# A change to a kernel

A Trainium2 kernel in raw Bass. Each change is traced through the code before it is run; then its result is given, and at the end why.

## The kernel

This version passes the check below. Parts that the changes do not touch are left out, as marked.

~~~python
from contextlib import ExitStack
import concourse.bass as bass
from concourse import mybir
F32 = mybir.dt.float32
BF16 = mybir.dt.bfloat16
I32 = mybir.dt.int32
ALU = mybir.AluOpType
ACT = mybir.ActivationFunctionType
AX = mybir.AxisListType
P = 128
T = 8192
NT = T // P
NB = 32
E = 8
C = 128
HID = 512
SL = 256
NX0 = 2 * T // SL + E - 1
NX1 = 2 * T // SL
CAP = 2048
QSLOT = [0, 0, 1, 1, 0, 2]
KSLOT = [0, 1, 0, 1, 2, 0]
NEG = -1.0e30
NH = NB * 16
KS = 12
NF = 3
MOE_AFTER = 9
def view(ap, off, dims):
    return bass.AP(tensor=ap.tensor, offset=ap.offset + off, ap=[list(ap.ap[0])] + [list(d) for d in dims])
def bcast(ap, axis, n):
    v = ap.unsqueeze(axis)
    shape = list(v.shape)
    shape[axis] = n
    return v.to_broadcast(shape)
class Order:
    def __init__(self, engine, sem):
        self.engine, self.sem, self.n = engine, sem, 0
    def mark(self, instruction):
        instruction.then_inc(self.sem, 1)
        self.n += 1
        return self.n
    def wait(self, n=None):
        self.engine.wait_ge(self.sem, self.n if n is None else n)
# ... lines 44 to 47 left out
def split_steps(n):
    b, h = n // 16, n % 16
    return [(b + 2, x, h - 3 * x) for x in range(4) if b + 2 < NB and 0 <= h - 3 * x <= 6]
def post_step(n):
    b, k = (n - 21) // 16, (n - 21) % 16
    return (b, k) if 0 <= b < NB and k < 12 else (None, None)
def stack_counts(b):
    before = range(b % 2, b + 1, 2)
    return (sum(192 if x > MOE_AFTER + 1 else 288 for x in before), sum(96 if x > MOE_AFTER + 1 else 0 for x in before))
def final_starts():
    starts, f = {}, 0
    for b in range(MOE_AFTER + 1, NB):
        for g in (0, 2):
            if f <= max(MOE_AFTER, b - 2):
                starts[f] = 8 * b + g
                f += 1
    for k in range(f, NB):
        starts[k] = 8 * NB + 2 + k - f
    return starts
FINAL = final_starts()
def final_steps(t):
    return [(f, t - FINAL[f]) for f in range(NB) if 1 <= t - FINAL[f] <= 6]
def barrier(e, s, upto):
    e.drain().then_inc(s.bar, 1)
    e.wait_ge(s.bar, upto)
def memory(nc, ctx, a, out):
    m = Mem()
    def sbx(stack, name, shape, dt=F32):
        return stack.enter_context(nc.sbuf_tensor("s_" + name, shape, dt))
    def sb(name, shape, dt=F32):
        return sbx(ctx, name, shape, dt)
    m.a = a
    m.PS = [ctx.enter_context(nc.psum_tensor(f"ps{k}", [P, 512], F32)) for k in range(8)]
    m.xd0 = nc.dram_tensor("xd0", (NX0 * SL, C), F32, kind="Internal").ap()
    m.yd0 = nc.dram_tensor("yd0", (NX0 * SL, C), F32, kind="Internal").ap()
    m.xd1 = nc.dram_tensor("xd1", (NX1 * SL + 2 * T, C), F32, kind="Internal").ap()
    m.yd1 = nc.dram_tensor("yd1", (NX1 * SL, C), F32, kind="Internal").ap()
    m.x1d = nc.dram_tensor("x1d", (T, C), F32, kind="Internal").ap().rearrange("(i p) c -> p i c", p=P)
# ... lines 86 to 99 left out
    m.scl = sb("scl", [P, 2])
# ... lines 101 to 112 left out
    def routing(stack, nm, mem=None):
        r = Mem()
        r.O = sbx(stack, nm + "O", [P, 2, NT, E])
        r.O2 = r.O[:].rearrange("p k i e -> p (k i) e")
        r.low = sbx(stack, nm + "low", [P, P])
        r.ones = sbx(stack, nm + "ones", [P, P])
        SA, TS = mem if mem else (sbx(stack, nm + x, [P, 2 * NT, E]) for x in ("SA", "TS"))
        r.SA, r.TS = SA[:, :, :], TS[:, :, :]
        r.pos = sbx(stack, nm + "pos", [P, 2 * NT])
        r.sf = sbx(stack, nm + "sf", [P, 2 * NT])
        r.base = sbx(stack, nm + "base", [P, 4, E])
        return r
# ... lines 125 to 136 left out
    m.r0.sc = m.SC
    fs.close()
    m.K6 = [[sb(f"K6{k}{h}", [P, 8, 512], BF16) for h in range(2)] for k in range(2)]
    m.PQ = [sb(f"PQ{k}", [P, 2, 3, 512], BF16) for k in range(2)]
    m.Q6 = [sb("Q60", [P, 8, 512], BF16)]
# ... lines 142 to 157 left out
    es.close()
    at = ExitStack()
    m.Q6.append(sbx(at, "Q61", [P, 8, 512], BF16))
    m.VM = [sbx(at, f"VM{k}", [P, 2 * 1024 + 64]) for k in range(2)]
    m.S1 = [sbx(at, f"S1{k}", [P, 384]) for k in range(5)]
    m.PP = [sbx(at, f"PP{k}", [P, 384]) for k in range(3)]
    m.YT = sbx(at, "YT", [P, 256])
    m.XB = sbx(at, "XB", [P, 2, C])
    m.YG = sbx(at, "YG", [P, 2, 2, C])
# ... lines 167 to 174 left out
    taken = [0]
    def from_rs(shape, dt=F32):
        n = shape[0] * (shape[1] if len(shape) == 2 else 1)
        w = n if dt == F32 else n // 2
        v = rs_words[:, taken[0]:taken[0] + w]
        taken[0] += w
        if dt != F32:
            v = v.bitcast(dt)
        return v.rearrange("p (a b) -> p a b", a=shape[0]) if len(shape) == 2 else v
    m.W1 = from_rs([3, P])
    m.OW = from_rs([2, P])
    m.OB = from_rs([C])
    m.BC = from_rs([64])
    m.MQ = from_rs([2, P], BF16)
    m.AUG = from_rs([16, P], BF16)
    m.MVt = [from_rs([256], BF16) for k in range(2)]
# ... lines 191 to 198 left out
    m.Q7 = [m.Q6[0][:].rearrange("p g n -> p (g n)")[:, 2048 * k:2048 * k + 2048].rearrange("p (g n) -> p g n", g=8)
            for k in range(2)]
    m.PR = [m.PQ[k][:].rearrange("p a b n -> p (a b n)")[:, 0:2304].rearrange("p (a n) -> p a n", a=3)
            for k in range(2)]
    bt = ExitStack()
    m.VN = [sbx(bt, f"VN{k}", [P, 4 * 2 * 576 + 64]) for k in range(2)]
    m.PX = [sbx(bt, f"PX{k}", [P, 512]) for k in range(3)]
    m.YC = sbx(bt, "YC", [P, 512])
    m.small1 = sbx(bt, "small1", [P, 2 * NT])
    m.mx = sbx(bt, "mx", [P, NT])
    m.r1 = routing(bt, "r1", [m.SS[:, 8 + 8 * k:16 + 8 * k, :].rearrange("p a (i e) -> p (a i) e", e=E) for k in range(2)])
    m.r1.sc = m.LG
    bt.close()
    xn_words = m.XN[:].rearrange("p i c -> p (i c)")
    def carver():
        used = [0]
        def carve(shape):
            n = 1
            for d in shape:
                n *= d
            v = xn_words[:, used[0]:used[0] + n]
            used[0] += n
            return v.rearrange("p (a b) -> p a b", a=shape[0]) if len(shape) == 2 else v
        return carve
# ... lines 223 to 239 left out
def semaphores(nc, ctx):
    s = Sems()
    def sem(name):
        return ctx.enter_context(nc.semaphore(name))
    s.bar = sem("barrier")
    s.v_seq, s.p_seq, s.a_seq = sem("v_seq"), sem("p_seq"), sem("a_seq")
    s.const, s.upb, s.sw, s.zero, s.w0, s.c1, s.bb = (sem("l_" + n) for n in ("const", "upb", "sw", "zero", "w0", "c1", "bb"))
# ... lines 247 to 260 left out
    s.vproj, s.vm, s.sc1, s.ev1, s.mask, s.sc2, s.prod, s.pv, s.yt = (sem(n) for n in (
        "vproj", "vm", "sc1", "ev1", "mask", "sc2", "prod", "pv", "yt"))
# ... lines 263 to 267 left out
    s.z1, s.kwin, s.vwin, s.kq, s.khi, s.kres, s.kmid, s.klo = (sem(n) for n in (
        "z1", "kwin", "vwin", "kq", "khi", "kres", "kmid", "klo"))
    s.su = [sem(f"l_su{k}") for k in range(2)]
    s.sq = [sem(f"l_sq{k}") for k in range(2)]
    s.scl_a, s.scl, s.val, s.vn, s.max, s.maxv, s.neg, s.mturn, s.mvt = (sem(n) for n in (
        "scl_a", "scl", "val", "vn", "max", "maxv", "neg", "mturn", "mvt"))
    s.sc, s.ex, s.wv, s.yc, s.rec, s.bc, s.yn, s.o1, s.given = (sem(n) for n in (
        "sc", "ex", "wv", "yc", "rec", "bc", "yn", "o1", "given"))
    s.zg = [sem(f"l_zg{k}") for k in range(NF)]
    s.zx = [sem(f"l_zx{k}") for k in range(NF)]
    s.out = [sem(f"l_out{k}") for k in range(NF)]
# ... lines 279 to 294 left out
def stack_queries(e, m, sem, b):
    k = b % 2
    for p_ in range(6):
        e.dma_start(m.Q7[k][16 * p_:16 * p_ + 16, :, :],
                    m.PR[k][:, QSLOT[p_]:QSLOT[p_] + 1, 0:256]).then_inc(sem, 16)
def stack_second(e, m, s, b):
# ... lines 301 to 305 left out
    else:
        e.wait_ge(s.sc, 8 * (b - 1))
    if b <= MOE_AFTER + 1:
        stack_queries(e, m, s.su[k], b)
# ... lines 310 to 313 left out
def expert_rows(e, m, s, x, n):
    X, Y = s.X[n], s.Y[n]
    def load(i):
        if i >= x.NXB:
            e.wait_ge(s.turn, x.base + i - x.NXB + 1)
        e.dma_start(x.X[i % x.NXB][:], x.xr[i]).then_inc(X[i % x.NXB], 16)
    def store(i):
        e.wait_ge(s.y, x.base + i + 1)
        e.dma_start(x.yr[i], x.Y[i % 2][:]).then_inc(Y[i % 2], 16)
# ... lines 323 to 332 left out
def sync_program(e, m, s):
# ... lines 334 to 338 left out
    e.dma_start(m.sbu[:], a["sb_up"].rearrange("(p j) -> p j", j=4)).then_inc(s.sw, 16)
    e.dma_start(m.sbd[:], a["sb_down"].partition_broadcast(P)).then_inc(s.sw, 16)
    e.wait_ge(s.zero_ready, 1)
    for k in range(8):
# ... lines 343 to 358 left out
    for n in range(NH + 20):
# ... lines 360 to 362 left out
        if n == 16 * 24:
            e.wait_ge(s.norm, 30)
            e.wait_ge(s.x1d[0], 16 * 11)
            e.wait_ge(s.x1d[1], 16 * 10)
            for d, src in ((m.W1, a["w1a"].rearrange("c (m n) -> c m n", m=3)),
                           (m.OW[0:64], a["o_w"].rearrange("(g p) n -> p g n", g=2)),
                           (m.OB, a["o_b"].partition_broadcast(P)), (m.BC, a["c_bc"]),
                           (m.MQ, a["c_mq"].bitcast(BF16).rearrange("p (h n) -> p h n", h=2)),
                           (m.AUG, a["c_aug"].bitcast(BF16).rearrange("p (h n) -> p h n", h=16)),
                           (m.MVt[0][0:64, :], a["c_mv"].bitcast(BF16)), (m.MVt[1][0:64, :], a["c_mv"].bitcast(BF16))):
                e.dma_start(d, src).then_inc(s.c1, 16)
        pb, k = post_step(n)
        if k == 4:
# ... lines 376 to 409 left out
def scatter_tile(e, m, xd, sem, i):
    for k in range(2):
        e.indirect_dma_start(out=xd, out_offset=bass.IndirectOffsetOnAxis(ap=m.slots[:, k, i:i + 1], axis=0),
                             in_=m.XN[:, i, :], in_offset=None).then_inc(sem, 16)
# ... lines 414 to 417 left out
    def load(i):
        k = i % x.NWB
        if i >= x.NWB:
            e.wait_ge(s.edown, i - x.NWB + 1)
        for h, src in ((0, up), (1, down)):
            e.indirect_dma_start(out=x.W[k][:, h, :], out_offset=None, in_=src,
                                 in_offset=bass.IndirectOffsetOnAxis(ap=m.idxw[:, i:i + 1], axis=0)).then_inc(s.W[0][k], 16)
        if i >= 5:
            e.wait_ge(s.y, i - 4)
        e.indirect_dma_start(out=m.DBt[i % 5][:], out_offset=None, in_=a["down_b"],
                             in_offset=bass.IndirectOffsetOnAxis(ap=m.idxb[:, i:i + 1], axis=0)).then_inc(s.W[0][k], 16)
# ... lines 429 to 432 left out
    src, dst = m.XT[:], m.XK.rearrange("p q n -> p (q n)")
# ... lines 434 to 444 left out
def gpsimd_program(e, m, s):
# ... lines 446 to 462 left out
    for n in range(NH + 20):
# ... lines 464 to 470 left out
        if n == 16 * 24:
# ... lines 472 to 474 left out
            for x in (m.XK, m.XV, m.MS[0][0], m.MS[0][1], m.MS[1][0], m.MS[1][1]):
                e.memset(x, 0.0).then_inc(s.z1, 1)
        if n < NH:
            for sb, x, k in split_steps(n):
# ... lines 479 to 486 left out
        pb, k = post_step(n)
# ... lines 488 to 501 left out
    barrier(e, s, 19)
    for k in range(2):
        e.memset(m.VN[k][:], 0.0).then_inc(s.z1, 1)
        e.wait_ge(s.z1, 7 + 2 * k)
        for q in range(8):
            i = e.memset(view(m.VN[k][:], q * 576 + 64, [[73, 8], [1, 1]]), 1.0)
        i.then_inc(s.z1, 1)
    for t in range(8 * NB + 12):
        b, g = t // 8, t % 8
        if g == 0 and MOE_AFTER + 1 <= b < NB - 1:
            e.wait_ge(s.kmid, b + 2)
            e.wait_ge(s.klo, b + 2)
            e.wait_ge(s.sc, 8 * b)
            stack_queries(e, m, s.sq[(b + 1) % 2], b + 1)
        if g < 2 and b + 3 < NB:
# ... lines 517 to 533 left out
def route_act(e, m, s, r, layer):
    for k in range(2):
        bank = m.PS[7 if layer == 0 else 6]
        e.wait_ge(s.cnt, 2 * layer + k + 1)
        e.wait_ge(s.wgt, layer + 1)
        e.copy(r.TS[:, k * NT:(k + 1) * NT, :].rearrange("p i e -> p (i e)"), bank[:]).then_inc(s.cnt_sb, 1)
        yield
def route_consts(e, m, s, r):
    e.dma_start(r.low[:], m.a["c_low"]).then_inc(s.const, 16)
    e.dma_start(r.ones[:], m.a["c_ones"]).then_inc(s.const, 16)
def split_act(e, m, s, i, k):
# ... lines 545 to 547 left out
    if k == 3:
        if b < 2:
            e.wait_ge(s.rq_v, i + 1)
        else:
            e.wait_ge(s.rq_p, i - 7)
            e.wait_ge(s.st[b % 2], 288 * (b // 2))
        e.copy(out, rq[:]).then_inc(s.hi, 1)
    if k == 5:
        if b >= 2 and x < 2:
            e.wait_ge(s.sub_p, 2 * (b - 2) + x + 1)
        else:
            e.wait_ge(s.sub_v, sub_v_count(i))
        e.copy(out, rq[:]).then_inc(s.mid, 1)
def sub_v_count(i):
    b, x = i // 4, i % 4
    return i + 1 if b < 2 else 8 + 2 * (b - 2) + x - 1
def value_copy(e, m, s, b):
    dst = view(m.VM[b % 2][:], 0, [[512, 4], [72, 8], [1, 8]])
    src = m.PS[6][:, 0:256].rearrange("p (g h d) -> p g h d", g=4, h=8)
    e.wait_ge(s.vproj, b + 1)
    e.wait_ge(s.zvm, 2)
    if b >= 2:
        e.wait_ge(s.pv, 16 * (b - 1))
    e.copy(dst, src).then_inc(s.vm, 1)
def value_windows(e, m, s, b, step):
    src, dst = m.XT[:], m.XV.rearrange("p q n -> p (q n)")
    if step == 0:
        e.wait_ge(s.z1, 6)
        e.wait_ge(s.xt, 17 + b)
        if b >= 1:
            e.wait_ge(s.val, b)
        e.copy(view(dst, 0, [[128, 4], [1, 64]]), view(src, b * 256, [[0, 4], [4, 64]]))
    for q in (0, 1) if step == 0 else (2, 3):
        lo, n = max(64 * q - 8, 0), 20 - 2 * (q in (0, 3))
        o = 128 * q + 64 + (6 if q == 0 else 0)
        i = e.copy(view(dst, o, [[3, n], [1, 3]]), view(src, b * 256 + lo + 1, [[4, n], [1, 3]]))
        if q == 3:
            i.then_inc(s.vwin, 1)
def split_second_act(e, m, s, b, step):
    k = b % 2
    if step == 0:
        e.wait_ge(s.kq, b + 1)
        if b < 2:
            e.wait_ge(s.st[k], 288 * (NB // 2))
        else:
            su, sq = stack_counts(b - 2)
            e.wait_ge(s.su[k], su)
            if sq:
                e.wait_ge(s.sq[k], sq)
        bank = m.PS[6 if b < 2 else 5]
        e.copy(m.PR[k][:, 0, 256:768], bank[:]).then_inc(s.khi, 1)
        e.copy(m.PR[k][:, 0, 0:256], m.PS[7][:, 0:256]).then_inc(s.khi, 1)
    if step == 2:
        e.wait_ge(s.kres, 2 * b + 2)
        e.copy(m.PR[k][:, 1, :], m.R1).then_inc(s.kmid, 1)
def value_pad(e, m, s, b):
    dst = view(m.VN[b % 2][:], 0, [[576, 8], [80, 8], [1, 8]])
    src = m.PS[6][:].rearrange("p (g h d) -> p g h d", g=8, h=8)
    e.wait_ge(s.val, b + 1)
    e.wait_ge(s.z1, 8 + 2 * (b % 2))
    if b >= 2:
        e.wait_ge(s.wv, 8 * (b - 1))
    e.copy(dst, src).then_inc(s.vn, 1)
def maximum_copy(e, m, s, b):
    e.wait_ge(s.mturn, b + 1)
    if b >= 2:
        e.wait_ge(s.sc, 8 * (b - 1))
    e.copy(m.MVt[b % 2][64:128, :], m.PS[7][64:128, 256:384].bitcast(BF16)).then_inc(s.mvt, 1)
def expert_act(e, m, s, x, n, func, bias):
    if n == 0:
# ... lines 618 to 620 left out
    def load(i):
        if n == 1 and i % 8 == 0:
            w = i // 8
            if w >= 2:
                e.wait_ge(s.edown, x.base + 8 * (w - 1))
            e.dma_start(x.W[w % 2][:, 0, :], m.a["w1"][w]).then_inc(s.W[1][w % 2], 16)
            e.dma_start(x.W[w % 2][:, 1, :], m.a["w2"][w].rearrange("(p j) n -> p (j n)", j=4)).then_inc(s.W[1][w % 2], 16)
# ... lines 628 to 636 left out
def scalar_program(e, m, s):
    a = m.a
    for dst, src in ((m.ident[:], a["c_ident"]), (m.small[:], a["c_small"]), (m.wgA[:, 0, :], a["g0"]),
                     (m.wgA[:, 1, :], a["g1"]), (m.bias8[:], a["bias"].partition_broadcast(P)),
                     (m.scl[:], a["us"].partition_broadcast(P))):
        e.dma_start(dst, src).then_inc(s.const, 16)
    e.wait_ge(s.const, 96)
    e.copy(m.identb[:], m.ident[:])
    e.dma_start(m.upb[:], a["up_b"].rearrange("e (p j) -> p e j", j=4)).then_inc(s.upb, 16)
    for g in range(16):
        e.wait_ge(s.xpose, g + 1)
        e.copy(m.XT[:, g * 512:g * 512 + 512], m.PS[g % 2][:]).then_inc(s.xt, 1)
    e.wait_ge(s.gate, 1)
    e.activation(m.SC[:], m.SC[:], ACT.Exp, scale=-1.0).then_inc(s.gate_exp, 1)
    e.wait_ge(s.sw, 64)
    for g in range(16):
# ... lines 653 to 671 left out
    for n in range(NH + 20):
        b, h = n // 16, n % 16
        if n < NH:
            e.wait_ge(s.sc1, n + 1)
            if n >= 5:
                e.wait_ge(s.prod, n - 4)
            e.mul(m.S1[n % 5][:], m.PS[n % 2][:, 0:384], 1.0 / 64.0).then_inc(s.ev1, 1)
        if 6 <= n < NH + 6 and (n - 6) % 16 == 15:
            yb = (n - 6) // 16
            e.wait_ge(s.pv, 16 * yb + 16)
            if yb >= 1:
                e.wait_ge(s.oproj, yb)
            e.copy(m.YT[:], m.PS[4][:, 0:256]).then_inc(s.yt, 1)
        pb, k = post_step(n)
        if k == 2:
            e.wait_ge(s.u, pb + 1)
            if pb >= 1:
                e.wait_ge(s.gated, pb)
            e.activation(m.EX[:], m.U[:], ACT.Tanh, scale=0.5).then_inc(s.tanh, 1)
        if k == 9:
            e.wait_ge(s.xpose, 17 + pb)
            e.copy(m.XT[:, pb * 256:pb * 256 + 256], m.PS[5][:, 256:512]).then_inc(s.xt, 1)
        if k == 11:
            e.wait_ge(s.lg1, pb + 1)
            e.copy(m.LG[:, 2 * pb:2 * pb + 2, :].rearrange("p c n -> p (c n)"), m.PS[5][:, 0:2 * E]).then_inc(s.lg_sb, 1)
        if n < NH:
            for sb, x, k in split_steps(n):
# ... lines 699 to 708 left out
    barrier(e, s, 19)
    e.activation(m.scl[:, 1:2], m.scl[:, 0:1], ACT.Exp, scale=-1.0).then_inc(s.scl_a, 1)
    value_pad(e, m, s, 0)
    gate = gate_act(e, m, s)
    e.wait_ge(s.scl, 1)
    for t in range(8 * NB + 12):
        b, g = t // 8, t % 8
        if b < NB:
            e.wait_ge(s.sc, t + 1)
            if t >= 3:
                e.wait_ge(s.wv, t - 2)
            e.activation(m.PX[t % 3][:], m.PS[2 + t % 2][:], ACT.Exp, scale=m.scl[:, 0:1]).then_inc(s.ex, 1)
            if b + 2 < NB and g in (0, 2) and b != MOE_AFTER + 1:
                split_second_act(e, m, s, b + 2, g)
            if b + 1 < NB and g < 2:
                value_windows(e, m, s, b + 1, g)
        for f, k in final_steps(t):
            if k == 5:
                e.wait_ge(s.fcomb, f + 1)
                if f >= NF:
                    e.wait_ge(s.fex, f - NF + 1)
                e.activation(m.ZE[f % NF], m.ZU[f % NF], ACT.Tanh, scale=0.5).then_inc(s.ftanh, 1)
        for _ in range(3):
            next(gate, None)
        if g == 7 and b < NB:
            if b + 1 < NB:
                value_pad(e, m, s, b + 1)
                maximum_copy(e, m, s, b + 1)
            e.wait_ge(s.wv, 8 * b + 8)
            if b >= 1:
                e.wait_ge(s.o1, b)
            e.copy(m.YC[0:72, :], m.PS[4][0:72, :]).then_inc(s.yc, 1)
        if t == 8 * (MOE_AFTER + 1) - 1:
            split_second_act(e, m, s, b + 3, 0)
            split_second_act(e, m, s, b + 3, 2)
# ... lines 744 to 746 left out
def gate_act(e, m, s):
    e.dma_start(m.small1[:], m.a["c_tok"]).then_inc(s.const, 16)
    yield
    e.wait_ge(s.gate, 2)
    e.activation(m.LG[:], m.LG[:], ACT.Exp).then_inc(s.gate_exp, 1)
    yield
    yield
    route_consts(e, m, s, m.r1)
    for _ in range(12):
        yield
    yield from route_act(e, m, s, m.r1, 1)
def route_dve(e, m, s, o, r, layer):
    O, O2, SA, TS, pos, sf, base = r.O, r.O2, r.SA, r.TS, r.pos, r.sf, r.base
    c1, s2 = SA[:, 0:NT, :], SA[:, NT:2 * NT, :]
# ... lines 761 to 805 left out
    src, dst, d = SA, TS, 1
# ... lines 807 to 810 left out
        src, dst, d = dst, src, 2 * d
        yield
    ex, inc = src, dst
# ... lines 814 to 816 left out
    bank = m.PS[7 if layer == 0 else 6]
# ... lines 818 to 887 left out
def gate_first(e, m, s, o):
    sc, base = m.SC, m.r0.base
# ... lines 890 to 911 left out
    UB = m.UB
# ... lines 913 to 926 left out
    mx, sc = m.mx, m.LG
# ... lines 928 to 940 left out
def statistics(e, m, s, o, i0, n, src, w6, tmp):
    done = [o.mark(e.bn_stats(w6[:, k, :], src[:, k, :])) for k in range(n)]
    for k in range(n):
        o.wait(done[k])
        last = e.bn_aggr(m.mv[:, i0 + k, :], w6[:, k, :])
    o.mark(last)
    o.wait()
    e.tensor_scalar(tmp[:, 0:n], m.mv[:, i0:i0 + n, 1], 1e-5, None, ALU.add).then_inc(s.var, 1)
def normalise(e, m, s, i0, n, src):
    for k in range(n):
        i = e.tensor_scalar(m.XN[:, i0 + k, :], src[:, k, :], m.mv[:, i0 + k, 0:1], m.rstd[:, i0 + k:i0 + k + 1],
                            ALU.subtract, ALU.mult)
    i.then_inc(s.norm, 1)
# ... lines 954 to 1017 left out
def split_second_dve(e, m, s, b, step):
    k = b % 2
    if step == 1:
        bank = m.PS[6 if b < 2 else 5]
        e.wait_ge(s.khi, 2 * b + 1)
        e.tensor_tensor(m.R1[:, 256:768], bank[:], m.PR[k][:, 0, 256:768], ALU.subtract).then_inc(s.kres, 1)
        e.wait_ge(s.khi, 2 * b + 2)
        e.tensor_tensor(m.R1[:, 0:256], m.PS[7][:, 0:256], m.PR[k][:, 0, 0:256], ALU.subtract).then_inc(s.kres, 1)
    if step == 3:
        e.wait_ge(s.kmid, b + 1)
        e.tensor_tensor(m.PR[k][:, 2, :], m.R1, m.PR[k][:, 1, :], ALU.subtract).then_inc(s.klo, 1)
def maxima_dve(e, m, s, b, k):
    hf, hq = k // 4, k % 4
    e.wait_ge(s.max, 8 * b + k + 1)
    e.tensor_reduce(m.MM[b % 2][:, hf, 4 * hq:4 * hq + 4], m.PS[k % 2][:].rearrange("p (x n) -> p x n", x=4),
                    AX.X, ALU.max).then_inc(s.maxv, 1)
def negate(e, m, s, o, b):
    k = b % 2
    MM, MR = m.MM[k], m.MR[k]
# ... lines 1037 to 1042 left out
        dst = [m.MS[k][hf][:, 64 + 16 * part:80 + 16 * part] for hf in range(2)]
# ... lines 1044 to 1053 left out
def second_post_dve(e, m, s, b, g):
    YC = m.YC
    if g == 1:
        e.wait_ge(s.yc, b + 1)
        e.reciprocal(YC[64:72, :], YC[64:72, :]).then_inc(s.rec, 1)
    if g == 5:
        e.wait_ge(s.bc, b + 1)
        e.tensor_tensor(YC[0:64, :], YC[0:64, :], m.PS[6][0:64, :], ALU.mult).then_inc(s.yn, 1)
    if g == 7:
        o = 2 * (b % KS)
        e.wait_ge(s.o1, b + 1)
        if b >= KS:
            e.wait_ge(s.taken, b - KS + 1)
        e.tensor_tensor(m.SS[:, o:o + 2, :], m.PS[6][:, 0:256].rearrange("p (c n) -> p c n", c=2), bcast(m.OB, 1, 2),
                        ALU.add).then_inc(s.given, 1)
def expert_dve(e, m, s, x, n, bias):
    if n == 1:
        e.wait_ge(s.bb, 32)
    def turned(i):
        e.wait_ge(s.turn, x.base + i + 1)
        if x.base + i >= 2:
            e.wait_ge(s.eup, 4 * (x.base + i - 1))
        e.tensor_copy(x.XG[i % 2][:], m.PS[6 + i % 2][:, 0:SL]).then_inc(s.xg, 1)
    def result(i):
        e.wait_ge(s.edown, x.base + i + 1)
        if n == 0:
            e.wait_ge(s.W[0][i % x.NWB], 48 * (i // x.NWB + 1))
        if i >= 2:
            e.wait_ge(s.Y[n][i % 2], 16 * (i // 2))
        e.tensor_tensor(x.Y[i % 2][:], m.PS[4 + i % 2][:, 0:SL].rearrange("p (t c) -> p t c", t=2),
                        bcast(bias(i), 1, 2), ALU.add).then_inc(s.y, 1)
# ... lines 1085 to 1091 left out
def vector_program(e, m, s):
    o = Order(e, s.v_seq)
    e.memset(m.pw[:], -0.5)
    def norm_statistics(k):
        e.wait_ge(s.x[k], 16)
        if k >= 2:
            e.wait_ge(s.rstd, k - 1)
        statistics(e, m, s, o, 8 * k, 8, m.XN[:, 8 * k:8 * k + 8, :], m.w6[k % 2], m.tmp[k % 2])
# ... lines 1100 to 1127 left out
    barrier(e, s, 14)
    e.memset(m.Q6[1][:], 0.0).then_inc(s.zq, 1)
    for n in range(NH + 20):
        b, h = n // 16, n % 16
        if 4 <= n < NH + 4:
            i = n - 4
            e.wait_ge(s.mask, i + 1)
            e.wait_ge(s.sc2, i + 1)
            if i >= 3:
                e.wait_ge(s.pv, i - 2)
            e.tensor_tensor(m.PP[i % 3][:], m.PS[2 + i % 2][:, 0:384], m.S1[i % 5][:], ALU.mult).then_inc(s.prod, 1)
        pb, pk = post_step(n)
        splits = split_steps(n) if n < NH else []
        for sb, x, k in splits:
# ... lines 1142 to 1159 left out
    o.wait()
    e.tensor_scalar(m.scl[:, 0:1], m.scl[:, 1:2], 8.0 ** -0.5, None, ALU.mult).then_inc(s.scl, 1)
    gate = gate_second(e, m, s, o)
    for t in range(8 * NB + 12):
# ... lines 1164 to 1173 left out
        for f, k in final_steps(t):
            z = f % NF
            U, ZG = m.ZU[z], m.ZG[z]
# ... lines 1177 to 1209 left out
def counts(e, m, s, r, layer, mat, sem, k):
    bank = m.PS[7 if layer == 0 else 6]
    e.wait_ge(s.onehot, layer + 1)
    e.wait_ge(s.const, (128, 176)[layer])
    e.matmul(bank[:], mat[:], r.O[:, k, :, :].rearrange("p i e -> p (i e)"), start=True, stop=True).then_inc(sem, 1)
# ... lines 1215 to 1217 left out
    pb = m.PS[6 + x % 2]
# ... lines 1219 to 1229 left out
def values_pe(e, m, s, b):
    if b == 0:
        e.wait_ge(s.rt, 7)
    elif b + 1 < NB:
        e.wait_ge(s.rt, 4 * (b + 1) + 3)
    else:
        e.wait_ge(s.vm, b)
    for c in range(2):
        i = e.matmul(m.PS[6][:, c * P:(c + 1) * P], m.XT[:, b * 256 + c * P:b * 256 + (c + 1) * P], m.W0[:, 8, :],
                     start=True, stop=True)
    i.then_inc(s.vproj, 1)
# ... lines 1241 to 1260 left out
        i.then_inc(s.lg1, 1)
def project(e, m, s, b):
    e.wait_ge(s.kwin, b + 1)
    e.wait_ge(s.c1, 128)
    if b == 0:
        e.wait_ge(s.vm, NB)
        e.wait_ge(s.rt, 4 * NB)
    else:
        e.wait_ge(s.kres, 2 * b)
    e.matmul(m.PS[6 if b < 2 else 5][:], m.W1[:, 1, :], m.XK.rearrange("p q n -> p (q n)"), start=True, stop=True)
    e.matmul(m.PS[7][:, 0:256], m.W1[:, 0, :], m.XT[:, b * 256:b * 256 + 256], start=True, stop=True).then_inc(s.kq, 1)
def values_second(e, m, s, b):
    e.wait_ge(s.vwin, b + 1)
    if b == 0:
        e.wait_ge(s.kres, 4)
    elif b == 1:
        e.wait_ge(s.cnt_sb, 4)
    else:
        e.wait_ge(s.given, b - 1)
    for q in range(4):
        i = e.matmul(m.PS[6][:, q * P:(q + 1) * P], m.XV[:, q, :], m.W1[:, 2, :], start=True, stop=True)
    i.then_inc(s.val, 1)
def stacked(e, s, b):
    su, sq = stack_counts(b)
    e.wait_ge(s.su[b % 2], su)
    if sq:
        e.wait_ge(s.sq[b % 2], sq)
def maxima_pe(e, m, s, b, k):
    x2, hf, hq = b % 2, k // 4, k % 4
    pb = m.PS[k % 2]
    stacked(e, s, b)
    e.wait_ge(s.c1, 128)
    if b == 0 and k < 2:
        e.wait_ge(s.ev1, NH)
    else:
        e.wait_ge(s.maxv, 8 * b + k - 1)
    e.matmul(pb[:], m.identb[:], bcast(m.MQ[:, hf, :], 1, 4), start=True, stop=False, skip_group_check=True)
    for x in range(4):
        h = 4 * hq + x
        for q2 in range(2):
            qb = 2 * hf + q2
            i = e.matmul(pb[64 * q2:64 * q2 + 64, x * P:(x + 1) * P], m.Q7[x2][:, h // 2, qb * 64:qb * 64 + 64],
                         m.K6[x2][h % 2][:, h // 2, qb * P:(qb + 1) * P], start=False, stop=(x == 3), skip_group_check=True)
    i.then_inc(s.max, 1)
def turn_max(e, m, s, b):
    e.wait_ge(s.neg, b + 1)
    if b >= 1:
        e.wait_ge(s.mvt, b)
    for hf in range(2):
        i = e.transpose(m.PS[7][:, 256 + hf * 64:256 + hf * 64 + 64].bitcast(BF16), m.MS[b % 2][hf], m.identb[:])
    i.then_inc(s.mturn, 1)
def second_scores(e, m, s, b, g):
    k, n, pb = b % 2, 8 * b + g, m.PS[2 + g % 2]
    stacked(e, s, b)
    e.wait_ge(s.mvt, b + 1)
    if n >= 2:
        e.wait_ge(s.ex, n - 1)
    for x in range(2):
        e.matmul(pb[:, x * 256:(x + 1) * 256], m.AUG[:, 2 * g + x, :], m.MVt[k], start=True, stop=False, skip_group_check=True)
        for qb in range(4):
            i = e.matmul(pb[:, x * 256 + qb * 64:x * 256 + qb * 64 + 64], m.K6[k][x][:, g, qb * P:(qb + 1) * P],
                         m.Q7[k][:, g, qb * 64:qb * 64 + 64], start=False, stop=True, skip_group_check=True)
    i.then_inc(s.sc, 1)
def weigh(e, m, s, b, g):
    n = 8 * b + g
    e.wait_ge(s.ex, n + 1)
    e.wait_ge(s.vn, b + 1)
    if b >= 1:
        e.wait_ge(s.yc, b)
    for x in range(2):
        G, hh = (2 * g + x) // 8, (2 * g + x) % 8
        for qb in range(4):
            o = qb * 1152 + G * 576 + hh * 72
            i = e.matmul(m.PS[4][0:72, G * 256 + qb * 64:G * 256 + qb * 64 + 64], m.VN[b % 2][:, o:o + 72],
                         m.PX[n % 3][:, x * 256 + qb * 64:x * 256 + qb * 64 + 64],
                         start=(hh == 0 and qb == 0), stop=(hh == 7), skip_group_check=True)
    i.then_inc(s.wv, 1)
def second_post_pe(e, m, s, b, g):
    if g == 4:
        e.wait_ge(s.rec, b + 1)
        e.wait_ge(s.vn, min(b + 2, NB))
        if b == 0:
            e.wait_ge(s.low_used, 4)
        e.matmul(m.PS[6][0:64, :], m.BC[64:72, :], m.YC[64:72, :], start=True, stop=True).then_inc(s.bc, 1)
    if g == 6:
        e.wait_ge(s.yn, b + 1)
        for c in range(2):
            for G in range(2):
                i = e.matmul(m.PS[6][:, c * P:(c + 1) * P], m.YC[0:64, G * 256 + c * P:G * 256 + (c + 1) * P],
                             m.OW[0:64, G, :], start=(G == 0), stop=(G == 1))
        i.then_inc(s.o1, 1)
def expert_pe(e, m, s, x, n):
    PS = m.PS
    def weights(i):
        if n == 0:
            e.wait_ge(s.W[0][i % x.NWB], 48 * (i // x.NWB + 1))
            return x.W[i % x.NWB]
        k = i // (CAP // SL)
        e.wait_ge(s.W[1][k % 2], 32 * (k // 2 + 1))
        return x.W[k % 2]
    def turn(i):
        e.wait_ge(s.X[n][i % x.NXB], 16 * (i // x.NXB + 1))
        if x.base + i >= 2:
            e.wait_ge(s.xg, x.base + i - 1)
        for t in range(2):
            ins = e.transpose(PS[6 + i % 2][:, t * P:(t + 1) * P], x.X[i % x.NXB][:, t, :], m.ident[:])
        ins.then_inc(s.turn, 1)
    def up(i):
        W = weights(i)
        e.wait_ge(s.xg, x.base + i + 1)
        for j in range(4):
            if x.base + i >= 1:
                e.wait_ge(s.eact, 4 * (x.base + i - 1) + j + 1)
            e.matmul(PS[j][:, 0:SL], view(W[:, 0, :], j, [[4, P]]), x.XG[i % 2][:], start=True, stop=True).then_inc(s.eup, 1)
    def down(i):
        W = weights(i)
        e.wait_ge(s.eact, 4 * (x.base + i) + 4)
        if x.base + i >= 2:
            e.wait_ge(s.y, x.base + i - 1)
        for c in range(2):
            for j in range(4):
                ins = e.matmul(PS[4 + i % 2][:, c * P:(c + 1) * P], x.HH[i % 2][:, j, c * P:(c + 1) * P],
                               W[:, 1, j * C:(j + 1) * C], start=(j == 0), stop=(j == 3))
        ins.then_inc(s.edown, 1)
    turn(0)
    for i in range(x.n):
        if i + 1 < x.n:
            turn(i + 1)
        up(i)
        if i >= 1:
            down(i - 1)
    down(x.n - 1)
def tensor_program(e, m, s):
    PS = m.PS
# ... lines 1395 to 1408 left out
    def shared_up(g):
        for j in range(4):
            if g >= 1:
                e.wait_ge(s.hact, 4 * (g - 1) + j + 1)
            e.matmul(PS[j][:], view(m.swu[:], j, [[4, P]]), m.XT[:, g * 512:(g + 1) * 512], start=True, stop=True).then_inc(s.sup, 1)
    def shared_down(g):
        pb = PS[4 + g % 2]
        e.wait_ge(s.hact, 4 * g + 4)
        if g >= 2:
            e.wait_ge(s.sout, g - 1)
        for c in range(4):
            for j in range(4):
                i = e.matmul(pb[:, c * P:(c + 1) * P], m.H[g % 2][:, j, c * P:(c + 1) * P], m.swd[:, j, :],
                             start=(j == 0), stop=(j == 3))
        i.then_inc(s.sdown, 1)
# ... lines 1424 to 1448 left out
    for n in range(NH + 20):
        b, h = n // 16, n % 16
        if n < NH:
            bank, K, Q, g = PS[n % 2], m.K6[b % 2][h % 2], m.Q6[b % 2], h // 2
            e.wait_ge(s.st[b % 2], 288 * (b // 2 + 1))
            if n >= 2:
                e.wait_ge(s.ev1, n - 1)
            e.matmul(bank[:, 0:256], K[:, g, 0:128], Q[:, g, 0:256], start=True, stop=True)
            e.matmul(bank[:, 256:384], K[:, g, 128:256], Q[:, g, 128:256], start=True, stop=True).then_inc(s.sc1, 1)
        if 4 <= n < NH + 4:
            i = n - 4
            ib, g = i // 16, (i % 16) // 2
            bank, K, Q = PS[2 + i % 2], m.K6[ib % 2][i % 2], m.Q6[ib % 2]
            if i >= 2:
                e.wait_ge(s.prod, i - 1)
            e.matmul(bank[:, 0:256], K[:, g, 256:384], Q[:, g, 256:512], start=True, stop=True)
            e.matmul(bank[:, 256:384], K[:, g, 384:512], Q[:, g, 384:512], start=True, stop=True).then_inc(s.sc2, 1)
        if 6 <= n < NH + 6:
            i = n - 6
            ib, ih = i // 16, i % 16
            G, hh = ih // 8, ih % 8
            o = PS[4][64 * G:64 * G + 64, :]
            v0 = G * 512 + hh * 64
            VM, PP = m.VM[ib % 2], m.PP[i % 3]
            e.wait_ge(s.prod, i + 1)
            e.wait_ge(s.vm, ib + 1)
            if ib >= 1:
                e.wait_ge(s.yt, ib)
            e.matmul(o[:, 0:256], VM[:, v0:v0 + 64], PP[:, 0:256], start=(hh == 0), stop=False, skip_group_check=True)
            e.matmul(o[:, 128:256], VM[:, 1024 + v0:1024 + v0 + 64], PP[:, 256:384], start=False, stop=(hh == 7),
                     skip_group_check=True).then_inc(s.pv, 1)
        if n == 499:
            project(e, m, s, 0)
        if n == 505:
# ... lines 1483 to 1485 left out
        pb, k = post_step(n)
# ... lines 1487 to 1498 left out
    for t in range(8 * NB + 8):
        b, g = t // 8, t % 8
        if b < NB:
            second_scores(e, m, s, b, g)
            if g >= 2:
                weigh(e, m, s, b, g - 2)
            if b + 1 < NB:
                for k in {4: (0, 1), 5: (2, 3, 4), 6: (5, 6, 7)}.get(g, ()):
                    maxima_pe(e, m, s, b + 1, k)
# ... lines 1508 to 1521 left out
                    e.wait_ge(s.low_used, 3)
                counts(e, m, s, m.r1, 1, m.r1.low, s.low, k)
        if g == 7 and b < NB:
            weigh(e, m, s, b, 6)
            if b + 3 < NB:
                project(e, m, s, b + 3)
            if b + 1 < NB:
                values_second(e, m, s, b + 1)
                turn_max(e, m, s, b + 1)
            weigh(e, m, s, b, 7)
        if t == 8 * (MOE_AFTER + 1) - 1:
            for k in (4, 6):
                second_post_pe(e, m, s, b, k)
            barrier(e, s, 24)
            expert_pe(e, m, s, m.x1, 1)
            barrier(e, s, 29)
def program(nc, a, out):
    with ExitStack() as ctx:
        m = memory(nc, ctx, a, out)
        s = semaphores(nc, ctx)
        sync_program(nc.sync, m, s)
        scalar_program(nc.scalar, m, s)
        vector_program(nc.vector, m, s)
        gpsimd_program(nc.gpsimd, m, s)
        tensor_program(nc.tensor, m, s)
def _bf16(x):
    import numpy as np
    u = np.ascontiguousarray(x, np.float32).view(np.uint32)
    return ((u + 0x7FFF + ((u >> 16) & 1)) >> 16).astype(np.uint16)
def _rounded(x):
    import numpy as np
    return (_bf16(x).astype(np.uint32) << 16).view(np.float32)
def _constants():
# ... lines 1555 to 1564 left out
    c["c_tok"] = np.tile(NX1 * SL + np.arange(2 * NT, dtype=f) * P, (P, 1)).astype(f)
# ... lines 1566 to 1572 left out
    cs[:, 0:256] = co.T[d % 4]
    cs[:, 256:] = si.T[d % 4] * np.where(d < 4, f(1), f(-1))[:, None]
    c["c_cs"] = cs
    bc = np.zeros((P, 64), f)
    for h in range(8):
        bc[64 + h, 8 * h:8 * h + 8] = 1
    c["c_bc"] = bc
    key = np.full((4, P), -10**6)
    for q in range(4):
        key[q, 0:64] = 4 * np.arange(64)
# ... lines 1583 to 1601 left out
def _order():
    return [(2 * (r % 8) + r // 64) * 8 + (r % 64) // 8 for r in range(P)]
def kernel(**inputs):
# ... lines 1605 to 1629 left out
    aps = {k[3:]: nc.dram_tensor(k, v.shape, mb.dt.from_np(v.dtype), kind="ExternalInput").ap() for k, v in arrays.items()}
    out = nc.dram_tensor("out_0", (T, C), mb.dt.float32, kind="ExternalOutput").ap()
# ... lines 1632 to 1635 left out
~~~

## The check

Each version is built for the chip and then run in the instruction-level simulator with its race detector on. The run must end, and the outputs must be finite and agree with the reference within bounds. A version can fail by a data race, a semaphore race, a deadlock, NaN or inf, wrong values, a read of memory that it has not written, or a refusal by the build. The simulator fills memory that was never written with NaN and refuses most reads of bytes that still belong to an earlier tile.

## Change 1, to the kernel above

~~~diff
--- before.py
+++ after.py
@@ -25,6 +25,8 @@
 KS = 12
 NF = 3
 MOE_AFTER = 9
+HEADS = [4 * (k % 4) + k // 4 for k in range(16)]
+PAIRS = [2 * (k % 4) + k // 4 for k in range(8)]
 def view(ap, off, dims):
     return bass.AP(tensor=ap.tensor, offset=ap.offset + off, ap=[list(ap.ap[0])] + [list(d) for d in dims])
 def bcast(ap, axis, n):
@@ -158,9 +160,9 @@
     es.close()
     at = ExitStack()
     m.Q6.append(sbx(at, "Q61", [P, 8, 512], BF16))
-    m.VM = [sbx(at, f"VM{k}", [P, 2 * 1024 + 64]) for k in range(2)]
+    m.VM = [sbx(at, f"VM{k}", [P, 2, 16, 32]) for k in range(2)]
     m.S1 = [sbx(at, f"S1{k}", [P, 384]) for k in range(5)]
-    m.PP = [sbx(at, f"PP{k}", [P, 384]) for k in range(3)]
+    m.PP = [sbx(at, f"PP{k}", [P, 384]) for k in range(8)]
     m.YT = sbx(at, "YT", [P, 256])
     m.XB = sbx(at, "XB", [P, 2, C])
     m.YG = sbx(at, "YG", [P, 2, 2, C])
@@ -182,9 +184,8 @@
             v = v.bitcast(dt)
         return v.rearrange("p (a b) -> p a b", a=shape[0]) if len(shape) == 2 else v
     m.W1 = from_rs([3, P])
-    m.OW = from_rs([2, P])
+    m.OW = from_rs([P])
     m.OB = from_rs([C])
-    m.BC = from_rs([64])
     m.MQ = from_rs([2, P], BF16)
     m.AUG = from_rs([16, P], BF16)
     m.MVt = [from_rs([256], BF16) for k in range(2)]
@@ -201,8 +202,9 @@
     m.PR = [m.PQ[k][:].rearrange("p a b n -> p (a b n)")[:, 0:2304].rearrange("p (a n) -> p a n", a=3)
             for k in range(2)]
     bt = ExitStack()
-    m.VN = [sbx(bt, f"VN{k}", [P, 4 * 2 * 576 + 64]) for k in range(2)]
-    m.PX = [sbx(bt, f"PX{k}", [P, 512]) for k in range(3)]
+    m.VN = [sbx(bt, f"VN{k}", [P, 4, 16, 32]) for k in range(2)]
+    m.ON = sbx(bt, "ON", [P, 4, 32])
+    m.PX = [sbx(bt, f"PX{k}", [P, 512]) for k in range(8)]
     m.YC = sbx(bt, "YC", [P, 512])
     m.small1 = sbx(bt, "small1", [P, 2 * NT])
     m.mx = sbx(bt, "mx", [P, NT])
@@ -271,8 +273,8 @@
     s.sq = [sem(f"l_sq{k}") for k in range(2)]
     s.scl_a, s.scl, s.val, s.vn, s.max, s.maxv, s.neg, s.mturn, s.mvt = (sem(n) for n in (
         "scl_a", "scl", "val", "vn", "max", "maxv", "neg", "mturn", "mvt"))
-    s.sc, s.ex, s.wv, s.yc, s.rec, s.bc, s.yn, s.o1, s.given = (sem(n) for n in (
-        "sc", "ex", "wv", "yc", "rec", "bc", "yn", "o1", "given"))
+    s.sc, s.ex, s.wv, s.yc, s.rec, s.yn, s.o1, s.given = (sem(n) for n in (
+        "sc", "ex", "wv", "yc", "rec", "yn", "o1", "given"))
     s.zg = [sem(f"l_zg{k}") for k in range(NF)]
     s.zx = [sem(f"l_zx{k}") for k in range(NF)]
     s.out = [sem(f"l_out{k}") for k in range(NF)]
@@ -365,8 +367,8 @@
             e.wait_ge(s.x1d[0], 16 * 11)
             e.wait_ge(s.x1d[1], 16 * 10)
             for d, src in ((m.W1, a["w1a"].rearrange("c (m n) -> c m n", m=3)),
-                           (m.OW[0:64], a["o_w"].rearrange("(g p) n -> p g n", g=2)),
-                           (m.OB, a["o_b"].partition_broadcast(P)), (m.BC, a["c_bc"]),
+                           (m.OW, a["o_w"]),
+                           (m.OB, a["o_b"].partition_broadcast(P)),
                            (m.MQ, a["c_mq"].bitcast(BF16).rearrange("p (h n) -> p h n", h=2)),
                            (m.AUG, a["c_aug"].bitcast(BF16).rearrange("p (h n) -> p h n", h=16)),
                            (m.MVt[0][0:64, :], a["c_mv"].bitcast(BF16)), (m.MVt[1][0:64, :], a["c_mv"].bitcast(BF16))):
@@ -502,10 +504,9 @@
     barrier(e, s, 19)
     for k in range(2):
         e.memset(m.VN[k][:], 0.0).then_inc(s.z1, 1)
-        e.wait_ge(s.z1, 7 + 2 * k)
-        for q in range(8):
-            i = e.memset(view(m.VN[k][:], q * 576 + 64, [[73, 8], [1, 1]]), 1.0)
-        i.then_inc(s.z1, 1)
+    e.memset(m.ON[:], 0.0).then_inc(s.z1, 1)
+    e.wait_ge(s.z1, 9)
+    e.memset(view(m.ON[:], 0, [[40, 4], [1, 8]]), 1.0).then_inc(s.z1, 1)
     for t in range(8 * NB + 12):
         b, g = t // 8, t % 8
         if g == 0 and MOE_AFTER + 1 <= b < NB - 1:
@@ -562,12 +563,12 @@
     b, x = i // 4, i % 4
     return i + 1 if b < 2 else 8 + 2 * (b - 2) + x - 1
 def value_copy(e, m, s, b):
-    dst = view(m.VM[b % 2][:], 0, [[512, 4], [72, 8], [1, 8]])
-    src = m.PS[6][:, 0:256].rearrange("p (g h d) -> p g h d", g=4, h=8)
+    dst = view(m.VM[b % 2][:], 0, [[128, 8], [40, 4], [1, 8]])
+    src = m.PS[6][:, 0:256].rearrange("p (g h d) -> p g h d", g=8, h=4)
     e.wait_ge(s.vproj, b + 1)
     e.wait_ge(s.zvm, 2)
     if b >= 2:
-        e.wait_ge(s.pv, 16 * (b - 1))
+        e.wait_ge(s.pv, 4 * (b - 1))
     e.copy(dst, src).then_inc(s.vm, 1)
 def value_windows(e, m, s, b, step):
     src, dst = m.XT[:], m.XV.rearrange("p q n -> p (q n)")
@@ -601,12 +602,12 @@
         e.wait_ge(s.kres, 2 * b + 2)
         e.copy(m.PR[k][:, 1, :], m.R1).then_inc(s.kmid, 1)
 def value_pad(e, m, s, b):
-    dst = view(m.VN[b % 2][:], 0, [[576, 8], [80, 8], [1, 8]])
-    src = m.PS[6][:].rearrange("p (g h d) -> p g h d", g=8, h=8)
+    dst = view(m.VN[b % 2][:], 0, [[128, 16], [40, 4], [1, 8]])
+    src = m.PS[6][:].rearrange("p (g h d) -> p g h d", g=16, h=4)
     e.wait_ge(s.val, b + 1)
-    e.wait_ge(s.z1, 8 + 2 * (b % 2))
+    e.wait_ge(s.z1, 8)
     if b >= 2:
-        e.wait_ge(s.wv, 8 * (b - 1))
+        e.wait_ge(s.wv, 2 * (b - 1))
     e.copy(dst, src).then_inc(s.vn, 1)
 def maximum_copy(e, m, s, b):
     e.wait_ge(s.mturn, b + 1)
@@ -678,7 +679,7 @@
             e.mul(m.S1[n % 5][:], m.PS[n % 2][:, 0:384], 1.0 / 64.0).then_inc(s.ev1, 1)
         if 6 <= n < NH + 6 and (n - 6) % 16 == 15:
             yb = (n - 6) // 16
-            e.wait_ge(s.pv, 16 * yb + 16)
+            e.wait_ge(s.pv, 4 * yb + 4)
             if yb >= 1:
                 e.wait_ge(s.oproj, yb)
             e.copy(m.YT[:], m.PS[4][:, 0:256]).then_inc(s.yt, 1)
@@ -715,9 +716,9 @@
         b, g = t // 8, t % 8
         if b < NB:
             e.wait_ge(s.sc, t + 1)
-            if t >= 3:
-                e.wait_ge(s.wv, t - 2)
-            e.activation(m.PX[t % 3][:], m.PS[2 + t % 2][:], ACT.Exp, scale=m.scl[:, 0:1]).then_inc(s.ex, 1)
+            if t >= 8:
+                e.wait_ge(s.wv, (t - 8) // 4 + 1)
+            e.activation(m.PX[t % 8][:], m.PS[2 + t % 2][:], ACT.Exp, scale=m.scl[:, 0:1]).then_inc(s.ex, 1)
             if b + 2 < NB and g in (0, 2) and b != MOE_AFTER + 1:
                 split_second_act(e, m, s, b + 2, g)
             if b + 1 < NB and g < 2:
@@ -734,10 +735,10 @@
             if b + 1 < NB:
                 value_pad(e, m, s, b + 1)
                 maximum_copy(e, m, s, b + 1)
-            e.wait_ge(s.wv, 8 * b + 8)
+            e.wait_ge(s.wv, 2 * b + 2)
             if b >= 1:
                 e.wait_ge(s.o1, b)
-            e.copy(m.YC[0:72, :], m.PS[4][0:72, :]).then_inc(s.yc, 1)
+            e.copy(m.YC[:], m.PS[4][:]).then_inc(s.yc, 1)
         if t == 8 * (MOE_AFTER + 1) - 1:
             split_second_act(e, m, s, b + 3, 0)
             split_second_act(e, m, s, b + 3, 2)
@@ -1055,10 +1056,10 @@
     YC = m.YC
     if g == 1:
         e.wait_ge(s.yc, b + 1)
-        e.reciprocal(YC[64:72, :], YC[64:72, :]).then_inc(s.rec, 1)
+        e.reciprocal(YC[:, 256:512], YC[:, 256:512]).then_inc(s.rec, 1)
     if g == 5:
-        e.wait_ge(s.bc, b + 1)
-        e.tensor_tensor(YC[0:64, :], YC[0:64, :], m.PS[6][0:64, :], ALU.mult).then_inc(s.yn, 1)
+        e.wait_ge(s.rec, b + 1)
+        e.tensor_tensor(YC[:, 0:256], YC[:, 0:256], YC[:, 256:512], ALU.mult).then_inc(s.yn, 1)
     if g == 7:
         o = 2 * (b % KS)
         e.wait_ge(s.o1, b + 1)
@@ -1133,9 +1134,9 @@
             i = n - 4
             e.wait_ge(s.mask, i + 1)
             e.wait_ge(s.sc2, i + 1)
-            if i >= 3:
-                e.wait_ge(s.pv, i - 2)
-            e.tensor_tensor(m.PP[i % 3][:], m.PS[2 + i % 2][:, 0:384], m.S1[i % 5][:], ALU.mult).then_inc(s.prod, 1)
+            if i >= 8:
+                e.wait_ge(s.pv, (i - 8) // 4 + 1)
+            e.tensor_tensor(m.PP[i % 8][:], m.PS[2 + i % 2][:, 0:384], m.S1[i % 5][:], ALU.mult).then_inc(s.prod, 1)
         pb, pk = post_step(n)
         splits = split_steps(n) if n < NH else []
         for sb, x, k in splits:
@@ -1261,7 +1262,7 @@
         i.then_inc(s.lg1, 1)
 def project(e, m, s, b):
     e.wait_ge(s.kwin, b + 1)
-    e.wait_ge(s.c1, 128)
+    e.wait_ge(s.c1, 112)
     if b == 0:
         e.wait_ge(s.vm, NB)
         e.wait_ge(s.rt, 4 * NB)
@@ -1289,7 +1290,7 @@
     x2, hf, hq = b % 2, k // 4, k % 4
     pb = m.PS[k % 2]
     stacked(e, s, b)
-    e.wait_ge(s.c1, 128)
+    e.wait_ge(s.c1, 112)
     if b == 0 and k < 2:
         e.wait_ge(s.ev1, NH)
     else:
@@ -1310,44 +1311,43 @@
         i = e.transpose(m.PS[7][:, 256 + hf * 64:256 + hf * 64 + 64].bitcast(BF16), m.MS[b % 2][hf], m.identb[:])
     i.then_inc(s.mturn, 1)
 def second_scores(e, m, s, b, g):
-    k, n, pb = b % 2, 8 * b + g, m.PS[2 + g % 2]
+    k, n, pb, h2 = b % 2, 8 * b + g, m.PS[2 + g % 2], PAIRS[g]
     stacked(e, s, b)
     e.wait_ge(s.mvt, b + 1)
     if n >= 2:
         e.wait_ge(s.ex, n - 1)
     for x in range(2):
-        e.matmul(pb[:, x * 256:(x + 1) * 256], m.AUG[:, 2 * g + x, :], m.MVt[k], start=True, stop=False, skip_group_check=True)
+        e.matmul(pb[:, x * 256:(x + 1) * 256], m.AUG[:, 2 * h2 + x, :], m.MVt[k], start=True, stop=False, skip_group_check=True)
         for qb in range(4):
-            i = e.matmul(pb[:, x * 256 + qb * 64:x * 256 + qb * 64 + 64], m.K6[k][x][:, g, qb * P:(qb + 1) * P],
-                         m.Q7[k][:, g, qb * 64:qb * 64 + 64], start=False, stop=True, skip_group_check=True)
+            i = e.matmul(pb[:, x * 256 + qb * 64:x * 256 + qb * 64 + 64], m.K6[k][x][:, h2, qb * P:(qb + 1) * P],
+                         m.Q7[k][:, h2, qb * 64:qb * 64 + 64], start=False, stop=True, skip_group_check=True)
     i.then_inc(s.sc, 1)
-def weigh(e, m, s, b, g):
-    n = 8 * b + g
-    e.wait_ge(s.ex, n + 1)
+def weigh(e, m, s, b, r):
+    n, P4 = 8 * b + 4 * r, m.PS[4]
+    e.wait_ge(s.ex, n + 4)
     e.wait_ge(s.vn, b + 1)
+    e.wait_ge(s.z1, 10)
     if b >= 1:
         e.wait_ge(s.yc, b)
     for x in range(2):
-        G, hh = (2 * g + x) // 8, (2 * g + x) % 8
+        hh = 2 * r + x
         for qb in range(4):
-            o = qb * 1152 + G * 576 + hh * 72
-            i = e.matmul(m.PS[4][0:72, G * 256 + qb * 64:G * 256 + qb * 64 + 64], m.VN[b % 2][:, o:o + 72],
-                         m.PX[n % 3][:, x * 256 + qb * 64:x * 256 + qb * 64 + 64],
-                         start=(hh == 0 and qb == 0), stop=(hh == 7), skip_group_check=True)
+            for c in range(4):
+                e.matmul(P4[32 * c:32 * c + 32, qb * 64:qb * 64 + 64], m.VN[b % 2][:, qb, 4 * c + hh, :],
+                         m.PX[(n + c) % 8][:, x * 256 + qb * 64:x * 256 + qb * 64 + 64],
+                         start=(hh == 0 and qb == 0), stop=(hh == 3), skip_group_check=True)
+        for c in range(4):
+            i = e.matmul(P4[32 * c:32 * c + 32, 256:512], m.ON[:, hh, :], m.PX[(n + c) % 8][:, x * 256:x * 256 + 256],
+                         start=False, stop=(hh == 3), skip_group_check=True)
     i.then_inc(s.wv, 1)
 def second_post_pe(e, m, s, b, g):
-    if g == 4:
-        e.wait_ge(s.rec, b + 1)
+    if g == 6:
+        e.wait_ge(s.yn, b + 1)
         e.wait_ge(s.vn, min(b + 2, NB))
         if b == 0:
             e.wait_ge(s.low_used, 4)
-        e.matmul(m.PS[6][0:64, :], m.BC[64:72, :], m.YC[64:72, :], start=True, stop=True).then_inc(s.bc, 1)
-    if g == 6:
-        e.wait_ge(s.yn, b + 1)
         for c in range(2):
-            for G in range(2):
-                i = e.matmul(m.PS[6][:, c * P:(c + 1) * P], m.YC[0:64, G * 256 + c * P:G * 256 + (c + 1) * P],
-                             m.OW[0:64, G, :], start=(G == 0), stop=(G == 1))
+            i = e.matmul(m.PS[6][:, c * P:(c + 1) * P], m.YC[:, c * P:(c + 1) * P], m.OW, start=True, stop=True)
         i.then_inc(s.o1, 1)
 def expert_pe(e, m, s, x, n):
     PS = m.PS
@@ -1449,7 +1449,7 @@
     for n in range(NH + 20):
         b, h = n // 16, n % 16
         if n < NH:
-            bank, K, Q, g = PS[n % 2], m.K6[b % 2][h % 2], m.Q6[b % 2], h // 2
+            bank, K, Q, g = PS[n % 2], m.K6[b % 2][HEADS[h] % 2], m.Q6[b % 2], HEADS[h] // 2
             e.wait_ge(s.st[b % 2], 288 * (b // 2 + 1))
             if n >= 2:
                 e.wait_ge(s.ev1, n - 1)
@@ -1457,26 +1457,26 @@
             e.matmul(bank[:, 256:384], K[:, g, 128:256], Q[:, g, 128:256], start=True, stop=True).then_inc(s.sc1, 1)
         if 4 <= n < NH + 4:
             i = n - 4
-            ib, g = i // 16, (i % 16) // 2
-            bank, K, Q = PS[2 + i % 2], m.K6[ib % 2][i % 2], m.Q6[ib % 2]
+            ib, head = i // 16, HEADS[i % 16]
+            bank, K, Q, g = PS[2 + i % 2], m.K6[ib % 2][head % 2], m.Q6[ib % 2], head // 2
             if i >= 2:
                 e.wait_ge(s.prod, i - 1)
             e.matmul(bank[:, 0:256], K[:, g, 256:384], Q[:, g, 256:512], start=True, stop=True)
             e.matmul(bank[:, 256:384], K[:, g, 384:512], Q[:, g, 384:512], start=True, stop=True).then_inc(s.sc2, 1)
-        if 6 <= n < NH + 6:
-            i = n - 6
-            ib, ih = i // 16, i % 16
-            G, hh = ih // 8, ih % 8
-            o = PS[4][64 * G:64 * G + 64, :]
-            v0 = G * 512 + hh * 64
-            VM, PP = m.VM[ib % 2], m.PP[i % 3]
-            e.wait_ge(s.prod, i + 1)
+        if 6 <= n < NH + 6 and (n - 6) % 4 == 3:
+            i = n - 9
+            ib, hh = i // 16, (i % 16) // 4
+            VM = m.VM[ib % 2]
+            e.wait_ge(s.prod, i + 4)
             e.wait_ge(s.vm, ib + 1)
             if ib >= 1:
                 e.wait_ge(s.yt, ib)
-            e.matmul(o[:, 0:256], VM[:, v0:v0 + 64], PP[:, 0:256], start=(hh == 0), stop=False, skip_group_check=True)
-            e.matmul(o[:, 128:256], VM[:, 1024 + v0:1024 + v0 + 64], PP[:, 256:384], start=False, stop=(hh == 7),
-                     skip_group_check=True).then_inc(s.pv, 1)
+            for c in range(2):
+                for x in range(4):
+                    ins = e.matmul(PS[4][32 * x:32 * x + 32, 128 * c:256], VM[:, c, 4 * x + hh, :],
+                                   m.PP[(i + x) % 8][:, 256 * c:256 + 128 * c], start=(hh == 0 and c == 0),
+                                   stop=(hh == 3 and c == 1), skip_group_check=True)
+            ins.then_inc(s.pv, 1)
         if n == 499:
             project(e, m, s, 0)
         if n == 505:
@@ -1500,8 +1500,8 @@
         b, g = t // 8, t % 8
         if b < NB:
             second_scores(e, m, s, b, g)
-            if g >= 2:
-                weigh(e, m, s, b, g - 2)
+            if g == 5:
+                weigh(e, m, s, b, 0)
             if b + 1 < NB:
                 for k in {4: (0, 1), 5: (2, 3, 4), 6: (5, 6, 7)}.get(g, ()):
                     maxima_pe(e, m, s, b + 1, k)
@@ -1522,16 +1522,14 @@
                     e.wait_ge(s.low_used, 3)
                 counts(e, m, s, m.r1, 1, m.r1.low, s.low, k)
         if g == 7 and b < NB:
-            weigh(e, m, s, b, 6)
             if b + 3 < NB:
                 project(e, m, s, b + 3)
             if b + 1 < NB:
                 values_second(e, m, s, b + 1)
                 turn_max(e, m, s, b + 1)
-            weigh(e, m, s, b, 7)
+            weigh(e, m, s, b, 1)
         if t == 8 * (MOE_AFTER + 1) - 1:
-            for k in (4, 6):
-                second_post_pe(e, m, s, b, k)
+            second_post_pe(e, m, s, b, 6)
             barrier(e, s, 24)
             expert_pe(e, m, s, m.x1, 1)
             barrier(e, s, 29)
@@ -1573,10 +1571,6 @@
     cs[:, 0:256] = co.T[d % 4]
     cs[:, 256:] = si.T[d % 4] * np.where(d < 4, f(1), f(-1))[:, None]
     c["c_cs"] = cs
-    bc = np.zeros((P, 64), f)
-    for h in range(8):
-        bc[64 + h, 8 * h:8 * h + 8] = 1
-    c["c_bc"] = bc
     key = np.full((4, P), -10**6)
     for q in range(4):
         key[q, 0:64] = 4 * np.arange(64)
~~~

### Trace

1. Hunks in diff order.
 - `HEADS` and `PAIRS`: new permutations.
 - `VM` becomes [P,2,16,32], `PP` has 8 slots, `OW` is [P,128], `BC` is gone.
 - `VN` becomes [P,4,16,32], `ON` [P,4,32] is new, `PX` has 8 slots.
 - `s.bc` is removed; the `c1` DMAs lose `BC`.
 - gpsimd: zeroing of `VN` and `ON` under `z1`.
 - `value_copy`, `value_pad`: new destinations and `pv`/`wv` counts.
 - ACT: `yt`, `ex` and `yc` waits; `YC` is copied whole.
 - DVE: reciprocal and product on `YC`; `PP` ring.
 - PE: `c1` at 112, `second_scores`, `weigh`, `second_post_pe`, score heads, `pv` groups, loop calls.
 - `c_bc` removed.

2. Space. `VM` falls from 2 x 8448 to 2 x 4096 bytes, 8704 less; `PP` gains 5 x 1536 = 7680. `VN` falls from 2 x 18688 to 2 x 8192, 20992 less; `PX` gains 10240 and `ON` 512. The `from_rs` area shrinks by 192 words. Each area gets smaller, so no growth arises.

3. First-layer head order. `HEADS[h] = 4*(h%4)+h//4`. Steps 0..3 give heads 0, 4, 8, 12; steps 4..7 give 1, 5, 9, 13; step 15 gives 15. `sc1` uses `HEADS[h]` and `sc2` uses `HEADS[i % 16]`, so both factors of `PP` belong to one head. In the `pv` group, i is a multiple of 4, hh=(i%16)//4, and slot `(i + x) % 8` holds step 4hh+x, head 4x+hh. The weight read is `VM[:, c, 4 * x + hh, :]`: same head. `value_copy` writes at 128*(4c+x)+40*h, which is row 4x+h, offset 8h. The source column is 32*(4c+x)+8h+d = 128c+8*head+d. Output partition 32x+8hh+d equals 8*head+d, the natural order that the old 64G+8hh+d also gave, so `YT` keeps its meaning. The gpsimd mask lines are left out; the printed lines show no dependence on head there.

4. First-layer PSUM. Does `start` in four quadrants of PS[4] damage sums? The Trainium skill's PSUM page says that a start clears the bits of the whole bank, but only in the written quadrants. For each x, c=0 at hh=0 starts its own quadrant and writes 0:256. Then c=1 adds to 128:256 from `PP[:, 256:384]`, and hh=1..3 add. Zero columns of `VM` add zeros, and those come from the memset that `zvm` 2 guards. No other start lands in the quadrant before the block ends.

5. `pv` counts. The groups run at n=9, 13, 17, 21, ..., 517, which is 128 = 4*32. DVE i=8 (n=12) waits `pv` 1, issued on PE at n=9 after `prod` 4, whose product is at DVE n=7. DVE i=12 (n=16) waits 2, from PE n=13, which needs `prod` 8. i=511 waits (503)//4+1=126, the group over 500..503, the last reader of that slot. `yt` at n=21+16yb waits 4yb+4, issued at the same n. `value_copy(b)` waits 4(b-1), all of block b-2, the last user of that `VM` slot. The next block's first group waits `yt` ib, issued by ACT at n=16ib+5. Neither reuse nor a cycle is left open.

6. Second-layer heads. `PAIRS` is 0,2,4,6,1,3,5,7. Slot t=8b+4r+c holds pair 2c+r, so half x is head 4c+2r+x = 4c+hh with hh=2r+x. `weigh` reads `VN[b % 2][:, qb, 4 * c + hh, :]`. `value_pad` writes 128*(4qb+c)+40h from column 32*(4qb+c)+8h, which is that same head. `AUG`, `K6` and `Q7` all use `h2`. Output rows are again 8*head+d.

7. The denominator region 256:512 has no start of its own: can it add to stale bytes? At hh=0 the qb=0 matmul in each quadrant starts and clears the whole bank's bits there; the `ON` matmuls come later in PE order, so the first overwrites and hh=1..3 add. Columns qb=1..3 likewise find clear bits. `ON[:, hh, 8hh:8hh+8]` is 1: offsets 40*h in a [4,32] tile are row h, column 8h. Rows outside the head's eight get zero, so each row carries its own head's sum. Every row of `YC[:, 256:512]` is therefore a positive sum and the reciprocal is finite.

8. `z1`. Six earlier memsets give 6, then `VN[0]` 7, `VN[1]` 8, `ON` 9, ones 10. Could `value_pad`'s wait for 8 be met by `ON` instead of `VN[1]`? The skill's PSUM page calls the GpSimd queue strict FIFO, but its GPSIMD page warns that a later Pool instruction may start on one core early. An instruction completes only when all eight cores are done, and each core works in order, so `ON` cannot complete before `VN[1]`. The ones memset waits 9, and `weigh` waits 10. Closed.

9. `wv` and `ex`. Two `weigh` per block. `weigh(0,0)` at g=5 needs `ex` 4; ACT t=8 waits `wv` 1; t=12 waits 2, issued at PE t=7 after `ex` 8. At t=255 the wait is 62, group 61 over 244..247, the slot's last reader. `value_pad(b)` waits 2(b-1); `yc` waits 2b+2. At g=7 ACT runs ex(7), then `value_pad`, `maximum_copy`, then `wv`; PE runs `project`, `values_second`, `turn_max`, then `weigh(b,1)`. ACT needs `val` and `mturn` before the `wv` that follows them, so the orders agree. `project` now precedes the old `weigh(b,6)`; its `kres` wait still guards PS[5] and PS[7].

10. Removed `bc` matmul. It carried `rec`, `vn` and, for b=0, `low_used` 4 before PS[6] was written. The g=6 call now waits `yn`, `vn` min(b+2,NB) and `low_used` 4. `yn` waits `rec`, so `YC` is both read and written after the reciprocal. Is the previous `given` read of PS[6] finished? `values_second(b+1)` waits `given` b; for the last block, `yn` follows `given` on the DVE queue. `yc` waits `o1` b before overwriting `YC`. At t=79 `yc` for b=9 follows `weigh(9,1)`, and o1(9) waits `vn` 11, issued by ACT in that trip. The DVE lines at that point are left out.

11. `c1`: seven DMAs remain, `W1`, `OW`, `OB`, `MQ`, `AUG`, two `MVt`: 7*16=112, matching both waits. `OW` as [128,128] loads `o_w` in natural order, and `YC[:, c*P:(c+1)*P]` over 128 rows contracts with it once. The printed code has no remaining use of `m.BC` or `s.bc`.

12. Weighing: no fault follows from the printed lines. The riskiest new access is the `ON` accumulation with `start=False`, closed by `start=(hh == 0 and qb == 0)` being issued first in every quadrant. The remaining risk is a left-out line that still uses an old count or head order. The forecast is a pass.

Verdict before the run: it passes the check (chance of passing: 83 in 100).

### Result

The version passed the check. It also gave the right result on a Trainium2 chip.

## Why change 1 passed

A near version deadlocked:

~~~text
DeadlockException: Deadlock detected!
simulate(): machine quiescent with 7 timeline(s) still parked — deadlock:
  Core 0: PE is stuck at I-28524 (EventSemaphore, just before kernel.py:1271): l_c1 (Sem109) is 112 and must be >= 128. Everything found on this core that adds to it has run; SP I-1027 (DMACopy, kernel.py:375) is the last in program order.
  Core 0: ACT is stuck at I-5754 (EventSemaphore, just before kernel.py:599): kq (Sem210) is 0 and must be >= 1. PE I-28526 (Matmult, kernel.py:1272) would add 1, but comes 2 instructions after I-28524, where PE is stuck; 31 more instructions would add to it.
[cut]
~~~

From that version to this one:

~~~diff
--- before.py
+++ after.py
@@ -1263,5 +1263,5 @@
 def project(e, m, s, b):
     e.wait_ge(s.kwin, b + 1)
-    e.wait_ge(s.c1, 128)
+    e.wait_ge(s.c1, 112)
     if b == 0:
         e.wait_ge(s.vm, NB)
@@ -1291,5 +1291,5 @@
     pb = m.PS[k % 2]
     stacked(e, s, b)
-    e.wait_ge(s.c1, 128)
+    e.wait_ge(s.c1, 112)
     if b == 0 and k < 2:
         e.wait_ge(s.ev1, NH)
~~~

The easiest break is the count on `s.c1`. The change drops the `BC` load from the list ending in `e.dma_start(d, src).then_inc(s.c1, 16)`. That leaves `W1`, `OW`, `OB`, `MQ`, `AUG` and two `MVt`: 7 x 16 = 112. Both printed waits, in `project` and `maxima_pe`, were lowered to `e.wait_ge(s.c1, 112)`.

The near version kept 128 in both. Its message says `l_c1` "is 112 and must be >= 128" and that every increment found has run. PE stops at I-28524. I-28526, which would give `kq`, lies two instructions later, so ACT waits for ever on `kq`. That I-28524 belongs to `project(0)` follows from the `kq` matmul after it. The wait in `maxima_pe` was not reached; alone it was not run, but 112 could not meet it either. The rule comes from the code and the message: a wait must not exceed the sum of its increments. In the kernel before the change, the eighth DMA, of `BC`, made 128 reachable.

The regrouped sums hold too. In `weigh`, `start=(hh == 0 and qb == 0)` clears the bank's bits in each 32-partition quadrant before the `ON` matmuls, so `start=False` there first overwrites and then adds (the Trainium skill's PSUM page).

The trace in hindsight. The forecast was right. Step 11 decided it against the near version: seven DMAs, 7*16=112, equal to both waits. Step 7 closes the denominator columns and steps 5 and 9 the ring reuse; recounted, the last waits are 126 for i=511 and 62 for t=255, each the slot's last reader. Steps 3, 4 and 10 leaned on left-out lines: the mask's independence of head, the memset behind `zvm`, and the DVE work at t=79. The pass and the right result on a chip settle those doubts for this version.

To carry over. When a change removes one DMA from a group that increments a shared semaphore, recount the remaining increments and lower every wait on the full count. When output moves to 32-partition groups, check that each group's first matmul in the bank carries the start.
